# A change to a kernel

A Trainium2 kernel in raw Bass. Each change is traced through the code before it is run; then its result is given, and at the end why.

## The inputs

From the reference program:

~~~python
kernel_name = 'mk_adj_resnorm_d2_adj_r2_647bff'
_drawn_inputs = setup_inputs
def setup_inputs(seed: int=0):
    np.random.seed(seed)
    _w = jnp.asarray
    def _rec_inputs():
        import jax
        import jax.numpy as jnp
        _gk = jax.random.key(seed)
        x = -0.0002928 + 1 * jax.random.normal(jax.random.fold_in(_gk, 1), (2048, 512), jnp.float32)
        _w = (1.0 + jnp.arange(2048, dtype=jnp.float32)) ** (-0.5)
        _w = _w / _w.mean()
        _pij = jnp.clip(0.0078125 * _w[:, None] * _w[None, :], 0.0, 1.0)
        _a = jax.random.uniform(jax.random.fold_in(_gk, 2), (2048, 2048)) < _pij
        _af = _a.astype(jnp.float32)
        adj = _af
        return (x, adj)
    x, adj = _rec_inputs()
    def _L0_gnn_setup():
        import jax, jax.numpy as jnp
        import numpy as np
        N = 2048
        D_IN = 512
        H = 16
        DH = D_IN // H
        ALPHA = 0.2
        MASK_VAL = -65500.0
        key = jax.random.key(seed)
        ks = jax.random.split(key, 7)
        x = jax.random.normal(ks[0], (N, D_IN), dtype=jnp.float32)
        adj = jax.random.randint(ks[1], (N, N), 0, 2).astype(jnp.float32)
        s = 1.0 / np.sqrt(D_IN)
        W_seq = jax.random.normal(ks[2], (D_IN, D_IN), dtype=jnp.float32) * s
        a1 = jax.random.normal(ks[3], (DH,), dtype=jnp.float32) / np.sqrt(DH)
        a2 = jax.random.normal(ks[4], (DH,), dtype=jnp.float32) / np.sqrt(DH)
        W_out = jax.random.normal(ks[5], (D_IN, D_IN), dtype=jnp.float32) * s
        b_out = jax.random.normal(ks[6], (D_IN,), dtype=jnp.float32) * 0.01
        return {'x': x, 'adj': adj, 'W_seq': W_seq, 'a1': a1, 'a2': a2, 'W_out': W_out, 'b_out': b_out}
    _L0_gnn_all = _L0_gnn_setup()
    _L0_gnn_in = {k: v for k, v in _L0_gnn_all.items() if k in ('W_seq', 'a1', 'a2', 'W_out', 'b_out')}
    del _L0_gnn_all
    def _L1_gnn_setup():
        import jax, jax.numpy as jnp
        import numpy as np
        N = 4096
        D = 512
        def adjacent_mat(adj):
            adj = adj + jnp.eye(adj.shape[0], dtype=adj.dtype)
            deg = jnp.sum(adj, axis=1)
            dinv = jnp.where(deg > 0, deg ** (-0.5), 0.0).astype(adj.dtype)
            return dinv[:, None] * adj * dinv[None, :]
        key = jax.random.key(seed)
        k1, k2 = jax.random.split(key)
        x = jax.random.normal(k1, (N, D), dtype=jnp.float32)
        Coefficient2 = 1e-08 * jnp.ones((N, N), dtype=jnp.float32)
        A = jax.random.uniform(k2, (N, N), dtype=jnp.float32)
        return {'x': x, 'Coefficient2': Coefficient2, 'A': A}
    _L1_gnn_all = _L1_gnn_setup()
    _L1_gnn_in = {k: v for k, v in _L1_gnn_all.items() if k in ()}
    del _L1_gnn_all
    return {'x': x, 'adj': adj, 'L0_gnn_W_seq': _L0_gnn_in['W_seq'], 'L0_gnn_a1': _L0_gnn_in['a1'], 'L0_gnn_a2': _L0_gnn_in['a2'], 'L0_gnn_W_out': _L0_gnn_in['W_out'], 'L0_gnn_b_out': _L0_gnn_in['b_out']}
def setup_inputs(seed=0):
    import zlib
    import numpy as np
    out = dict(_drawn_inputs(seed))
    spreads = {}
    factors = {}
    for name, (base, spread) in spreads.items():
        noise = np.random.default_rng([zlib.crc32(name.encode()), seed]).standard_normal(out[name].shape)
        drawn = base * np.exp(spread * noise) if base else spread * noise
        out[name] = jnp.asarray(drawn.astype(out[name].dtype))
    for name, factor in factors.items():
        out[name] = (out[name] * factor).astype(out[name].dtype)
    return out
~~~

## The kernel

This version passes the check below. Parts that the changes do not touch are left out, as marked.

~~~python
import numpy as np
import concourse.bass as bass
from concourse import mybir
from contextlib import ExitStack
def gat_then_normalised_adjacency(nc, x, adj, w_seq, a1, a2, w_out, b_out, x_t, adj_t, adj_p, adj_tp, out, s1_rows, seq_copy):
    f32, bf16, f16 = mybir.dt.float32, mybir.dt.bfloat16, mybir.dt.float16
    i8, i32, f8 = mybir.dt.int8, mybir.dt.int32, mybir.dt.float8e4
    ALU, ACT, AX = mybir.AluOpType, mybir.ActivationFunctionType, mybir.AxisListType
    P = 128
    N, D = x.shape
    NT = N // P
    H = 16
    DH = D // H
    DV = DH + 1
    KC = D // P
# ... lines 16 to 23 left out
    CLAMP = 20.0
    NG = 16
    NQ = 4
    NE = 4
    NS = 4
    NC = 4
    NP = 6
# ... lines 31 to 55 stand in the diff
            return ctx.enter_context(nc.sbuf_tensor(name, shape, dt))
        def sem(name):
            return ctx.enter_context(nc.semaphore(name))
        MT = sb("MT", [P, NT, N], i8)
        MT8 = MT[:, :, :].bitcast(f8)
        MT32 = MT[:, :, :].bitcast(i32)
        SEQ = sb("SEQ", [P, NT, H, DV], f32)
        X1 = SEQ[:, :, :, :].rearrange("p t h d -> p t (h d)")
        RG = sb("RG", [P, 8192], f32)
        adj_f = RG[:, :].rearrange("p (u n) -> p u n", u=NA)
        G32 = RG[:, :].bitcast(i32).rearrange("p (s n) -> p s n", s=NG)
        G8 = RG[:, :].bitcast(f8).rearrange("p (s n) -> p s n", s=NG)
        XH = RG[:, :].bitcast(f16).rearrange("p (l t d) -> p l t d", l=2, t=NT)
        RZ = sb("RZ", [P, 8192], f32)
        ZH = RZ[:, :].bitcast(f16).rearrange("p (l t d) -> p l t d", l=2, t=NT)
        Z = RZ[:, 0:2048].bitcast(i8).rearrange("p (s n) -> p s n", s=NZ)
        Z32 = RZ[:, 0:2048].bitcast(i32).rearrange("p (s n) -> p s n", s=NZ)
        ZD = RZ[:, 2048:3072].bitcast(i8).rearrange("p (s n) -> p s n", s=2)
        ZD32 = RZ[:, 2048:3072].bitcast(i32).rearrange("p (s n) -> p s n", s=2)
        S1B = [RZ[:, 6144:8192], RZ[:, 4096:6144]]
        WS = RZ[:, 4096:6144].rearrange("p (k d) -> p k d", k=KC)
        WO = RZ[:, 6144:8192].rearrange("p (k d) -> p k d", k=KC)
# ... lines 78 to 95 stand in the diff
        S2P = RP[:, :].bitcast(bf16).rearrange("p (u t i) -> p u t i", u=NP, t=NT)
        S2Q = RQ[:, :].bitcast(bf16).rearrange("p (u t i) -> p u t i", u=NQ, t=NT)
        def panel(t):
            if t < NQ:
                return S2Q[:, t]
            if t < NQ + NP:
                return S2P[:, t - NQ]
# ... lines 103 to 109 stand in the diff
        id2 = sb("id2", [P, P], bf16)
        mone = sb("mone", [P, 1], f32)
        ones = sb("ones", [P, P], bf16)
        TAB = sb("TAB", [P, 5, H, NT], f32)
        S1, S2, EE, FF, RHO = (TAB[:, i] for i in range(5))
        VC = sb("VC", [P, 3, H], f32)
        VM, C2, N2 = (VC[:, i, :] for i in range(3))
        RV = sb("RV", [P, H], f32)
        red = sb("red", [P, 2, 3 * HH], f32)
        TOPS = sb("TOPS", [3 * HH, 2], f32)
        TOPB = sb("TOPB", [3 * HH, 2, P], f32)
        LONE = sb("LONE", [P, NT], bf16)
        LONES = sb("LONES", [P, 1], bf16)
        WID = sb("WID", [P, 4], f32)
# ... lines 124 to 126 left out
        CS = sb("CS", [P, NT], f32)
        ROW = sb("ROW", [P, NT], f32)
        DINV = sb("DINV", [P, NT], f32)
# ... lines 130 to 135 left out
        vps = sb("vps", [P, 2], f32)
        rstd = sb("rstd", [P, 2], f32)
        mhalf = sb("mhalf", [P, NT], f32)
        PS = ctx.enter_context(nc.psum_tensor("bank", [P, 8, 512], f32))
        pb = [PS[:, i, :] for i in range(8)]
        consts = sem("consts")
        wseq_in = [sem(f"wseq_in{k}") for k in range(KC)]
# ... lines 143 to 149 stand in the diff
        x_in = [sem(f"x_in{g}") for g in range(NT // GT)]
        adj_in = [sem(f"adj_in{u}") for u in range(NA)]
        seq_ps = sem("seq_ps")
        seq_sb = sem("seq_sb")
        products_done = sem("products_done")
        s_sb = sem("s_sb")
        adjb_done = sem("adjb_done")
        dve = sem("dve_step")
# ... lines 158 to 182 left out
        s1T_ps = sem("s1T_ps")
        s1T_sb = sem("s1T_sb")
        s1_stored = sem("s1_stored")
# ... lines 186 to 188 left out
        s1b_in = [sem(f"s1b_in{u}") for u in range(2)]
        v2_ready = sem("v2_ready")
        hi_ready = sem("hi_ready")
        pn_ready = sem("pn_ready")
        z_ready = sem("z_ready")
        zd_ready = sem("zd_ready")
        g_ready = sem("g_ready")
        g_used = sem("g_used")
        banks_free = sem("banks_free")
        low_sb = sem("low_sb")
        hid_done = sem("hid_done")
        deg_done = sem("deg_done")
# ... lines 201 to 231 left out
        class Steps:
            def __init__(self, s):
                self.s, self.n, self.made = s, 0, 0
            def mark(self, ins):
                ins.then_inc(self.s, 1)
                self.n = self.n + 1
                self.made = self.made + 1
            def wait(self, eng):
                eng.wait_ge(self.s, self.n)
            def enter(self, i, start, per):
                self.base, self.start, self.per, self.made = self.n, start, per, 0
                self.n = i * per + (self.base - start * per)
            def leave(self, end):
                assert self.made == self.per
# ... lines 246 to 259 stand in the diff
        def _(sp):
            def load_x(g):
                sp.dma_start(XT[g], x_t[:, g * GT * P:(g + 1) * GT * P].rearrange("(k p) i -> p k i", p=P)).then_inc(x_in[g], 16)
            def load_adj(t):
                if t >= NA:
                    sp.wait_ge(adjb_done, t - NA + 1)
                sp.dma_start(adj_f[:, t % NA, :], adj_t[t * P:(t + 1) * P, :]).then_inc(adj_in[t % NA], 16)
            def load_s1(h, q):
# ... lines 268 to 275 stand in the diff
                             SEQ[:, ts, e * HH:(e + 1) * HH, :]).then_inc(seq_stored, 16)
            sp.dma_start(XT[0][:, :, 0:P], x_t[:, 0:P].rearrange("(k p) i -> p k i", p=P)).then_inc(x0_in, 16)
            for k in range(KC):
                sp.dma_start(WS[:, k, 0:DD], w_seq[k * P:(k + 1) * P, 0:DD]).then_inc(wseq_in[k], 16)
            sp.dma_start(XT[0][:, :, P:GT * P], x_t[:, P:GT * P].rearrange("(k p) i -> p k i", p=P)).then_inc(x_in[0], 16)
            for i, a in enumerate((a1, a2)):
                sp.dma_start(AV[:, i, :], a.rearrange("(o d) -> o d", o=1).broadcast_to([P, DH])).then_inc(a_in, 16)
            for g in range(1, GT):
# ... lines 284 to 286 left out
            for t in range(GT - 1, NT):
                if t == 11:
                    store_s1(0)
                if t == 12:
                    sp.wait_ge(s1_stored, 16)
                    for q in range(NS):
                        load_s1(0, q)
                load_adj(t)
            sp.wait_ge(seq_ps, 2 * NT)
            for q in range(NS):
                load_s1(1, q)
            for q in range(NC):
                sp.wait_ge(g_ready, 3 * q + 1)
# ... lines 300 to 306 stand in the diff
                        sp.wait_ge(s1_stored, 32)
# ... lines 308 to 314 stand in the diff
                sp.dma_start(WO[:, k, :], w_out[k * P:(k + 1) * P, :]).then_inc(wout_in, 16)
            sp.dma_start(BB, b_out.rearrange("(o d) -> o d", o=1).broadcast_to([P, D])).then_inc(bb_in, 16)
            def load_xr(t, u):
                sp.dma_start(xr[:, u, :], x[DS(t * P, P), :]).then_inc(xr_in[u], 16)
            def general_loads():
                sp.wait_ge(hid_done, H)
                sp.wait_ge(g_used, H * NT + NG)
                sp.dma_start(SEQ[:, :, :, :].rearrange("p t h d -> p (t h d)"), seq_copy[:, :]).then_inc(gen_seq_in, 16)
                with sp.Fori(0, H) as h:
# ... lines 324 to 423 left out
        def _(pe):
            mm, tr = nc.tensor.matmul, nc.tensor.transpose
            pe.wait_ge(consts, 5)
            def seq_product(n):
# ... lines 428 to 432 left out
                if e == 0 and t >= GT and t % GT == 0:
                    pe.wait_ge(x_in[t // GT], 16)
                if n == NT:
                    pe.wait_ge(wseq2_in, 16)
                if n >= 4:
                    pe.wait_ge(seq_sb, n - 3)
                for k in range(KC):
                    if n == 0:
                        pe.wait_ge(wseq_in[k], 16)
# ... lines 442 to 457 stand in the diff
            def spread_tops(e, bank):
                pe.wait_ge(top_sb, e + 1)
# ... lines 460 to 521 stand in the diff
                    pe.wait_ge(gen_diag, h + 1)
                    for k in range(4):
                        last = mm(pb[k][:, :], onesf, WT[:, k * 512:(k + 1) * 512], start=True, stop=True)
                    last.then_inc(gen_s2_ps, 1)
                    with pe.Fori(0, NT) as t:
                        pe.wait_ge(gen_exp, h * NT + t + 1)
                        for j in range(NT):
                            last = tr(pb[j // 4][:, (j % 4) * P:(j % 4 + 1) * P], SCO[:, j * P:(j + 1) * P], idf[:, :])
                        last.then_inc(gen_wt_ps, 1)
                        pe.wait_ge(gen_wt_sb, h * NT + t + 1)
                        for j in range(NT):
                            last = mm(pb[4][:, 0:DV], WT[:, j * P:(j + 1) * P],
# ... lines 534 to 541 left out
            def hid_transpose(t, ks):
                if t >= 2:
                    pe.wait_ge(hT_sb, t + 1)
                for k in ks:
                    last = tr(pb[t % 2][:, k * P:(k + 1) * P], X1[:, t, k * P:(k + 1) * P], idf[:, :])
                last.then_inc(hT_ps, 1)
            def out_product(t, ks):
# ... lines 549 to 551 left out
                for k in ks:
                    last = mm(pb[2 + t % 2][:, :], hT[:, t % 2, k * P:(k + 1) * P], WO[:, k, :], start=(k == 0), stop=(k == KC - 1))
                if ks[-1] == KC - 1:
                    last.then_inc(o_ps, 1)
            def y_part(j):
                pe.wait_ge(xl_done, j + 1)
                for i in range(NE):
                    for l in range(2):
                        last = mm(pb[NQ + i][:, :], S2Q[:, i, j, :], XH[:, l, j, :],
# ... lines 561 to 582 left out
            def y_product(t):
# ... lines 584 to 586 left out
                for j in range(NT):
                    for l in range(2):
                        last = mm(pb[(t + NQ) % 8][:, :], panel(t)[:, j, :], XH[:, l, j, :],
                                  start=(j == 0 and l == 0), stop=(j == NT - 1 and l == 1))
                last.then_inc(y_ps, 1)
            def o_product(t, js):
# ... lines 593 to 596 left out
                for j in js:
                    if t == 0:
                        pe.wait_ge(yv_done, j + 1)
                    for l in range(2):
                        last = mm(pb[(t + NQ) % 8][:, :], MT8[:, j, t * P:(t + 1) * P], ZH[:, l, j, :],
# ... lines 602 to 614 left out
        def _(sc):
            A = nc.scalar.activation
            def cast_adj(t):
                sc.wait_ge(adj_in[t % NA], (t // NA) * 16 + 16)
                A(MT8[:, t, :], adj_f[:, t % NA, :], ACT.Copy, saturate=False, accum_out=CS[:, t:t + 1]).then_inc(adjb_done, 1)
            def move_seq(n):
# ... lines 621 to 631 stand in the diff
                A(FF[:, hs], EE[:, hs], ACT.Exp, scale=SLOPE).then_inc(act, 1)
                A(RHO[:, hs], RHO[:, hs], ACT.Exp, scale=1.0 - SLOPE).then_inc(act, 1)
                sc.wait_ge(act, 2 * e + 2)
                A(EE[:, hs], EE[:, hs], ACT.Exp).then_inc(texp_out, 1)
            def high_operands(h):
                sc.wait_ge(v2_ready, h * 2 + 2)
                if h >= 2:
# ... lines 639 to 680 stand in the diff
                if t >= 2:
                    sc.wait_ge(o_ps, t - 1)
                A(hT[:, t % 2, lo * P:hi * P], pb[t % 2][:, lo * P:hi * P], ACT.Copy).then_inc(hT_sb, 1)
            def elu_exp(t):
                sc.wait_ge(v_added, t + 1)
                A(ee[:, t % 2, :], vv[:, t % 2, :], ACT.Exp).then_inc(ex_done, 1)
            def high_x(t):
                sc.wait_ge(x1_done, t + 1)
                A(XH[:, 0, t, :], X1[:, t, 0:D], ACT.Copy, scale=DSX[:, t:t + 1]).then_inc(xh_done, 1)
# ... lines 690 to 725 left out
        def _(ve):
# ... lines 727 to 736 left out
            def tops_of_rows(e):
                ve.wait_ge(vm_done, (e + 1) * NT)
                own.mark(V.tensor_reduce(red[:, e, 0:HH], VMT.rearrange("p t h -> p h t")[:, e * HH:(e + 1) * HH, :], AX.X, ALU.max))
                ve.wait_ge(s_sb, (e + 1) * NT)
                own.mark(V.tensor_reduce(red[:, e, HH:2 * HH], half(e, S2), AX.X, ALU.max))
                own.wait(ve)
                own.mark(V.tensor_scalar(half(e, S2), half(e, S2), -1.0, None, ALU.mult))
                own.wait(ve)
                V.tensor_reduce(red[:, e, 2 * HH:3 * HH], half(e, S2), AX.X, ALU.max).then_inc(red_done, 1)
            def tops(e, bank):
                ve.wait_ge(red_ps, e + 1)
                own.mark(V.tensor_reduce(TOPS[:, e:e + 1], bank[0:3 * HH, 0:P], AX.X, ALU.max))
                own.wait(ve)
# ... lines 750 to 757 stand in the diff
                own.mark(V.scalar_tensor_tensor(half(e, EE), half(e, S2), -1.0, c2b, ALU.mult, ALU.subtract))
                own.mark(V.tensor_tensor(half(e, RHO), half(e, S1), c2b, ALU.add))
                own.mark(V.tensor_scalar(half(e, VM), half(e, VM), 1e-30, None, ALU.max))
                own.wait(ve)
                V.tensor_scalar(half(e, RHO), half(e, RHO), -CLAMP, CLAMP, ALU.max, ALU.min).then_inc(texp_in, 1)
                own.mark(V.tensor_copy(SEQ[:, :, e * HH:(e + 1) * HH, DH], half(e, VM).unsqueeze(1).broadcast_to([P, NT, HH])))
                own.mark(V.reciprocal(half(e, RV), half(e, VM)))
                own.wait(ve)
                own.mark(V.tensor_scalar(half(e, RV), half(e, RV), TOP, None, ALU.mult))
            def tables(e):
                own.wait(ve)
                rvb = half(e, RV).unsqueeze(2).broadcast_to([P, HH, NT])
                ve.wait_ge(texp_out, e + 1)
                own.mark(V.tensor_tensor(half(e, EE), half(e, EE), rvb, ALU.mult))
                own.mark(V.tensor_tensor(half(e, FF), half(e, FF), rvb, ALU.mult))
                own.wait(ve)
                V.memset(RD[:, :], 1.0).then_inc(tabs_done, 1)
            def prep(h):
                own.wait(ve)
                for e, tab in enumerate((EE, FF)):
# ... lines 778 to 792 stand in the diff
            def add_sums(h):
                own.wait(ve)
                own.mark(V.scalar_tensor_tensor(ND, TN[:, :, 0, :], TINY, ND, ALU.add, ALU.add))
                own.wait(ve)
                own.mark(V.memset(TB[:, :, IB - 1, 0:DV], 0.0))
            def norms(h):
                own.wait(ve)
                own.mark(V.reciprocal(RD[:, :], ND[:, :, DH]))
            def hidden_head(h):
                if h % HH == 0:
                    ve.wait_ge(seq_stored, 16 * NC * (h // HH + 1))
                own.wait(ve)
# ... lines 805 to 856 stand in the diff
                    tops_of_rows(0)
                if n == PE_TR:
# ... lines 859 to 882 stand in the diff
                own.mark(V.tensor_reduce(WID[:, 0:1], RV[:, :], AX.X, ALU.max))
                own.wait(ve)
                own.mark(V.tensor_scalar(WID[:, 1:2], WID[:, 0:1], SPREAD, None, ALU.is_gt))
                own.wait(ve)
# ... lines 887 to 897 stand in the diff
            V.tensor_scalar(DSX[:, :], DINV[:, :], XS, None, ALU.mult).then_inc(dscale, 1)
            V.tensor_scalar(DSZ[:, :], DINV[:, :], 0.5 / XS * ZS, None, ALU.mult).then_inc(dscale, 1)
            ve.wait_ge(dscale, 2)
            att_head(H - 1)
            whole_sums(H - 1)
            scale_sums(H - 1)
            add_sums(H - 1)
            norms(H - 1)
            hidden_head(H - 1)
# ... lines 907 to 1029 left out
~~~

## The check

Each version is built for the chip and then run in the instruction-level simulator with its race detector on. The run must end, and the outputs must be finite and agree with the reference within bounds. A version can fail by a data race, a semaphore race, a deadlock, NaN or inf, wrong values, a read of memory that it has not written, or a refusal by the build. The simulator fills memory that was never written with NaN and refuses most reads of bytes that still belong to an earlier tile.

## Change 1, to the kernel above

~~~diff
--- before.py
+++ after.py
@@ -31,25 +31,28 @@
     LAG = 5
     NZ = 4
     OWN = (1, 4, 6, 9, 12, 14)
-    NV = NT - len(OWN)
     IB = 4
     NB = NT // IB
-    CW = 3 * DV
-    WW = 4 * DV
     HH = H // 2
     DD = D // 2
     SEQ_BANK = (0, 1, 4, 5)
-    ROW_BANK = (2, 3, 2, 3, 2, 3, 6, 7)
     CAST_AT = (4, 7, 10, 12, 13, 15, 16, 17, 19, 20, 22, 23, 24, 26, 27, 29)
-    PE_TR, PE_TOP = 19, 21
-    EXP_AT, HIGH_AT = 22, 25
-    LONE_AT = 128
-    ACTZ = [j for j in range(NT) if j not in OWN]
+    PE_S1, PE_TR, PE_TOP = 18, 18, 20
+    EXP_AT, HIGH_AT = 23, 26
+    EARLY_G = {28: 0, 30: 1}
+    EARLY_Z = {27: 2, 30: 3}
+    ROW_HEAD, LONE_HEAD = 2, 5
+    LONE_AT = 500
+    OWNS = ((0, 1, 4, 6, 9, 12, 14),) + (OWN,) * (H - 1)
+    ACTS = [[j for j in range(NT) if j not in o] for o in OWNS]
+    ZBASE = [sum(len(a) for a in ACTS[:h]) for h in range(H + 1)]
+    DBASE = [sum(len(o) for o in OWNS[:h]) for h in range(H + 1)]
+    ZTILES = [h * NT + j for h in range(H) for j in ACTS[h]]
     NA = 4
     GT = 4
     AT_PREP, AT_EVAC, AT_HIGH, AT_LOW, AT_HID = 4, 7, 8, 11, 13
     AT_LOWS = 9
-    assert WW * (IB - 1) + CW <= 512 and 2 * NB == 8
+    assert (4 * (IB - 1) + 3) * (DV + 1) <= 512 and 2 * NB == 8
     ctx = ExitStack()
     with ctx:
         def sb(name, shape, dt):
@@ -78,18 +81,20 @@
         wk = RZ[:, 0:4096].rearrange("p (b u d) -> p b u d", b=4, u=2)
         hT, xr, vv, ee = wk[:, 0], wk[:, 1], wk[:, 2], wk[:, 3]
         rr = RZ[:, 4096:5120].rearrange("p (u d) -> p u d", u=2)
-        PNB = 2 * NT * 6 * DV
+        PNW = NT * 6 * (DV + 1) // 2
         RP = sb("RP", [P, 3 * NT * P], f32)
-        assert PNB // 2 + NT * 5 * DV <= 3 * NT * P
-        PN = RP[:, 0:PNB // 2].bitcast(f16).rearrange("p (u t c d) -> p u t c d", u=2, t=NT, c=6)
-        o = PNB // 2
+        def operands(h):
+            w = DV + 1 if h == ROW_HEAD else DV
+            o = (h % 2) * PNW
+            return RP[:, o:o + NT * 3 * w].bitcast(f16).rearrange("p (t c d) -> p t c d", t=NT, c=6)
+        o = 2 * PNW
         TN = RP[:, o:o + 2 * NT * DV].rearrange("p (t c d) -> p t c d", t=NT, c=2)
         TB = TN.rearrange("p (b i) c d -> p b i (c d)", i=IB)
         ND = TN[:, :, 1, :]
         o += 2 * NT * DV
         V2 = RP[:, o:o + NT * 2 * DV].rearrange("p (t e d) -> p t e d", t=NT, e=2)
         RQ = sb("RQ", [P, NQ * NT * P // 2], f32)
-        VMT = RP[:, 5280:5280 + NT * H].rearrange("p (t h) -> p t h", t=NT)
+        VMT = RP[:, o + NT * 2 * DV:o + NT * 2 * DV + NT * H].rearrange("p (t h) -> p t h", t=NT)
         XT = [m.rearrange("p (k i) -> p k i", k=KC)
               for m in (RZ[:, 0:2048], RZ[:, 2048:4096], RQ[:, 0:2048], RQ[:, 2048:4096])]
         PRD = RP[:, 2048:3072].rearrange("p (u e h d) -> p u e h d", u=2, e=2, h=HH)
@@ -103,7 +108,7 @@
             return S2Q[:, t - NQ - NP] if t < 2 * NQ + NP else S2P[:, t - 2 * NQ - NP]
         W5 = sb("W5", [P, 4, D], f32)
         BB = W5[:, 0, :]
-        s1T = W5[0:HH, :, :].rearrange("p k d -> p (k d)")
+        s1T = W5[:, 1, 0:2 * P].rearrange("p (e q) -> p e q", e=2)
         yw = W5[:, 2:4, :]
         idf = sb("idf", [P, P], f32)
         idb = sb("idb", [P, P], bf16)
@@ -143,7 +148,8 @@
         wseq2_in = sem("wseq2_in")
         x0_in = sem("x0_in")
         a_in = sem("a_in")
-        row_ps = sem("row_ps")
+        low_row_sb = sem("low_row_sb")
+        lone_ps = sem("lone_ps")
         row_sb = sem("row_sb")
         lone_done = sem("lone_done")
         vc_done = sem("vc_done")
@@ -246,14 +252,16 @@
                 self.n = self.base + (end - self.start) * self.per
         block = ctx.enter_context(nc.Block())
         DS = bass.ds
-        def wide_sums(u):
-            return PS[:, u * NB:(u + 1) * NB, 0:(IB - 1) * WW].rearrange("p b (i e c) -> p b i e c", i=IB - 1, e=2)[:, :, :, 0, :]
-        def narrow_sums(u):
-            return PS[:, u * NB:(u + 1) * NB, (IB - 1) * WW:(IB - 1) * WW + 2 * DV]
-        def wide_lows(u):
-            return PS[:, u * NB:(u + 1) * NB, 0:(IB - 1) * WW].rearrange("p b (i e c) -> p b i e c", i=IB - 1, e=2)[:, :, :, 1, :]
-        def narrow_lows(u):
-            return PS[:, u * NB:(u + 1) * NB, (IB - 1) * WW + 2 * DV:(IB - 1) * WW + 3 * DV]
+        def wide(h, e):
+            d = DV + 1 if h == ROW_HEAD else DV
+            u = h % 2
+            v = PS[:, u * NB:(u + 1) * NB, 0:(IB - 1) * 4 * d]
+            return v.rearrange("p b (i e c) -> p b i e c", i=IB - 1, e=2)[:, :, :, e, :]
+        def narrow(h, lo, hi):
+            d = DV + 1 if h == ROW_HEAD else DV
+            u = h % 2
+            o = (IB - 1) * 4 * d
+            return PS[:, u * NB:(u + 1) * NB, o + lo * d:o + hi * d]
         def rows(m):
             return m.rearrange("p (b i) d -> p b i d", i=IB)
         @block.sync
@@ -268,8 +276,8 @@
                 i = slice(q * (N // NS), (q + 1) * (N // NS))
                 sp.dma_start(S1B[h % 2][:, i], s1_rows[h:h + 1, i].broadcast_to([P, N // NS])).then_inc(s1b_in[h % 2], 16)
             def store_s1(e):
-                sp.wait_ge(s1T_sb, (e + 1) * KC)
-                sp.dma_start(s1_rows[e * HH:(e + 1) * HH, :], s1T).then_inc(s1_stored, 16)
+                sp.wait_ge(s1T_sb, e + 1)
+                sp.dma_start(s1_rows.rearrange("h (t p) -> (h t) p", p=P)[e * P:(e + 1) * P, :], s1T[:, e, :]).then_inc(s1_stored, 16)
             def store_seq(e, q):
                 ts = slice(q * (NT // NC), (q + 1) * (NT // NC))
                 sp.dma_start(seq_copy.rearrange("p (t h d) -> p t h d", t=NT, h=H)[:, ts, e * HH:(e + 1) * HH, :],
@@ -300,7 +308,7 @@
                 store_seq(0, q)
             store_s1(1)
             for h in range(2, H):
-                sp.wait_ge(z_ready, (h - 1) * NV)
+                sp.wait_ge(z_ready, ZBASE[h - 1])
                 for q in range(NS):
                     sp.wait_ge(g_ready, (h - 1) * NT + 3 * q)
                     if h == HH:
@@ -308,7 +316,7 @@
                     load_s1(h, q)
                     if h == 3:
                         store_seq(1, q)
-            sp.wait_ge(z_ready, (H - 1) * NV)
+            sp.wait_ge(z_ready, ZBASE[H - 1])
             sp.wait_ge(g_ready, (H - 1) * NT)
             for k in range(KC):
                 sp.wait_ge(g_ready, (H - 1) * NT + 3 * k)
@@ -442,16 +450,9 @@
                     last = mm(pb[SEQ_BANK[n % 4]][:, 0:DD], XT[t // GT][:, k, (t % GT) * P:(t % GT + 1) * P],
                               WS[:, k, e * DD:(e + 1) * DD], start=(k == 0), stop=(k == KC - 1))
                 last.then_inc(seq_ps, 1)
-            def score_row(n):
-                t, e, g = n % NT, n // NT, n // GT
-                pe.wait_ge(s_sb, n + 1)
-                if g >= 2 and t % GT == 0:
-                    pe.wait_ge(s1T_sb, g - 1)
-                if g == 6:
-                    pe.wait_ge(vc_done, 1)
-                last = tr(pb[ROW_BANK[g]][0:HH, (t % GT) * P:(t % GT + 1) * P], S1[:, e * HH:(e + 1) * HH, t], idf[:, :])
-                if t % GT == GT - 1:
-                    last.then_inc(s1T_ps, 1)
+            def score_rows(e, bank):
+                pe.wait_ge(s_sb, (e + 1) * NT)
+                tr(bank[:, 0:P], S1[:, e * HH:(e + 1) * HH, :].rearrange("p h t -> p (h t)"), idf[:, :]).then_inc(s1T_ps, 1)
             def turn_tops(e, bank):
                 pe.wait_ge(red_done, e + 1)
                 tr(bank[0:3 * HH, 0:P], red[:, e, :], idf[:, :]).then_inc(red_ps, 1)
@@ -460,62 +461,55 @@
                 mm(bank[:, 0:3 * HH], TOPB[:, e, :], idf[0:3 * HH, 0:3 * HH], start=True, stop=True).then_inc(top_ps, 1)
             for n in range(2 * NT):
                 seq_product(n)
-                if n >= 3:
-                    score_row(n - 3)
+                if n == PE_S1:
+                    score_rows(0, pb[2])
                 if n == PE_TR:
                     turn_tops(0, pb[6])
                 if n == PE_TOP:
                     spread_tops(0, pb[7])
             pe.sem_inc(g_used, NG)
-            pe.wait_ge(seq_sb, 2 * NT - 1)
-            for j in range(NT):
-                pe.wait_ge(adjb_done, j + 1)
-                for i in range(NT):
-                    last = mm(pb[4][:, i:i + 1], MT8[:, j, i * P:(i + 1) * P], ones[:, 0:1], start=(j == 0 and i == 0),
-                              stop=(j == NT - 1), skip_group_check=True)
-            last.then_inc(row_ps, 1)
+            pe.wait_ge(seq_sb, 2 * NT - 2)
             def second_half(j):
-                if j == 3:
-                    for n in range(2 * NT - 3, 2 * NT):
-                        score_row(n)
-                if j == 6:
+                if j == 5:
                     pe.wait_ge(seq_sb, 2 * NT)
-                    pe.wait_ge(row_sb, 1)
+                    score_rows(1, pb[6])
                     turn_tops(1, pb[4])
-                if j == 10:
-                    pe.wait_ge(lone_done, 1)
-                    mm(pb[5][:, LONE_AT:LONE_AT + 1], ones[:, :], LONES[:, :], start=True, stop=True)
+                if j == 9:
                     spread_tops(1, pb[5])
             for h in range(H):
                 u = h % 2
                 pe.wait_ge(pn_ready, h + 1)
-                if h == 0:
-                    pe.wait_ge(s1T_sb, KC + 2)
                 if h == 1:
-                    pe.wait_ge(s1T_sb, 2 * KC)
+                    pe.wait_ge(s1T_sb, 2)
                     pe.wait_ge(vc_done, 2)
                 if h >= 2:
                     pe.wait_ge(banks_free, 2 * h - 2)
                 for j in range(NT):
                     s = (h * NT + j) % NG
                     pe.wait_ge(g_ready, h * NT + (j + 1))
-                    high, low, edge = (PN[:, u, j, c:c + 2, :].rearrange("p c d -> p (c d)") for c in (0, 2, 4))
-                    both = PN[:, u, j, 0:4, :].rearrange("p c d -> p (c d)")
+                    d = DV + 1 if h == ROW_HEAD else DV
+                    pn = operands(h)[:, j, :, :]
+                    high, low, edge = (pn[:, c:c + 2, :].rearrange("p c d -> p (c d)") for c in (0, 2, 4))
+                    both = pn[:, 0:4, :].rearrange("p c d -> p (c d)")
                     for i in range(NT):
-                        bank, c = pb[u * NB + i // IB], (i % IB) * WW
+                        bank, c = pb[u * NB + i // IB], (i % IB) * 4 * d
                         step, mask = G8[:, s, i * P:(i + 1) * P], MT8[:, j, i * P:(i + 1) * P]
                         ends = dict(stop=(j == NT - 1), skip_group_check=True)
                         if i % IB < IB - 1:
-                            mm(bank[:, c:c + WW], step, both, start=(j == 0 and i % IB == 0), **ends)
-                            last = mm(bank[:, c:c + WW].rearrange("p (e c d) -> p e c d", e=2, c=2)[:, :, 1, :], mask,
-                                      PN[:, u, j, 4:6, :], start=False, **ends)
+                            mm(bank[:, c:c + 4 * d], step, both, start=(j == 0 and i % IB == 0), **ends)
+                            last = mm(bank[:, c:c + 4 * d].rearrange("p (e c d) -> p e c d", e=2, c=2)[:, :, 1, :], mask,
+                                      pn[:, 4:6, :], start=False, **ends)
                         else:
-                            mm(bank[:, c:c + 2 * DV], step, high, start=False, **ends)
-                            mm(bank[:, c:c + 2 * DV], step, low, start=False, **ends)
-                            last = mm(bank[:, c + DV:c + 3 * DV], mask, edge, start=False, **ends)
+                            mm(bank[:, c:c + 2 * d], step, high, start=False, **ends)
+                            mm(bank[:, c:c + 2 * d], step, low, start=False, **ends)
+                            last = mm(bank[:, c + d:c + 3 * d], mask, edge, start=False, **ends)
                     last.then_inc(g_used, 1)
                     if h == 0:
                         second_half(j)
+                if h == LONE_HEAD:
+                    pe.wait_ge(lone_done, 1)
+                    mm(pb[2 * NB - 1][:, LONE_AT:LONE_AT + 1], ones[:, :], LONES[:, :], start=False, stop=True,
+                       skip_group_check=True).then_inc(lone_ps, 1)
             def general_products():
                 pe.wait_ge(gen_seq_in, 16)
                 with pe.Fori(0, H) as h:
@@ -621,11 +615,9 @@
                 t, e = n % NT, n // NT
                 sc.wait_ge(seq_ps, n + 1)
                 A(SEQ[:, t, e * HH:(e + 1) * HH, 0:DH], pb[SEQ_BANK[n % 4]][:, 0:DD].rearrange("p (h d) -> p h d", d=DH), ACT.Copy).then_inc(seq_sb, 1)
-            def move_s1(g):
-                sc.wait_ge(s1T_ps, g + 1)
-                if g == KC:
-                    sc.wait_ge(s1_stored, 16)
-                A(s1T[:, (g % KC) * 512:(g % KC + 1) * 512], pb[ROW_BANK[g]][0:HH, :], ACT.Copy).then_inc(s1T_sb, 1)
+            def move_s1(e, bank):
+                sc.wait_ge(s1T_ps, e + 1)
+                A(s1T[:, e, :], bank[:, 0:P], ACT.Copy).then_inc(s1T_sb, 1)
             def exponentials(e):
                 hs = slice(e * HH, (e + 1) * HH)
                 sc.wait_ge(texp_in, e + 1)
@@ -639,42 +631,51 @@
                     sc.wait_ge(g_used, NG + (h - 1) * NT)
                 if h == 1:
                     sc.wait_ge(s_sb, 2 * NT)
-                A(PN[:, h % 2, :, 0:5:4, :], V2[:, :, :, :], ACT.Copy).then_inc(hi_ready, 1)
+                A(operands(h)[:, :, 0:5:4, 0:DV], V2[:, :, :, :], ACT.Copy).then_inc(hi_ready, 1)
+            def low_sums(h):
+                sc.wait_ge(g_used, NG + (h + 1) * NT)
+                if h >= 1:
+                    sc.wait_ge(hid_done, h)
+                if h == LONE_HEAD:
+                    sc.wait_ge(lone_ps, 1)
+                if h == ROW_HEAD:
+                    for c in range(2):
+                        A(TB[:, :, 0:IB - 1, c * DV:(c + 1) * DV], wide(h, 1)[:, :, :, c * (DV + 1):c * (DV + 1) + DV], ACT.Copy).then_inc(low_row_sb, 1)
+                    A(TB[:, :, IB - 1, DV:2 * DV], narrow(h, 2, 3)[:, :, 0:DV], ACT.Copy).then_inc(low_sb, 2)
+                else:
+                    A(TB[:, :, 0:IB - 1, :], wide(h, 1), ACT.Copy).then_inc(low_sb, 1)
+                    A(TB[:, :, IB - 1, DV:2 * DV], narrow(h, 2, 3), ACT.Copy).then_inc(low_sb, 1)
+            def step(h, j):
+                u, m = h % 2, ZBASE[h] + ACTS[h].index(j)
+                if j == ACTS[h][0]:
+                    sc.wait_ge(s1b_in[u], (h // 2 + 1) * 16 * NS)
+                if m >= NZ:
+                    sc.wait_ge(g_ready, ZTILES[m - NZ] + 1)
+                A(Z[:, m % NZ, :], S1B[u], ACT.Sign, bias=S2[:, h, j:j + 1], scale=-1.0).then_inc(z_ready, 1)
             for n in range(2 * NT):
                 move_seq(n)
-                if n % GT == 3 and n > GT:
-                    move_s1((n - 7) // GT)
+                if n == PE_S1 + 1:
+                    move_s1(0, pb[2])
                 if n == EXP_AT:
                     exponentials(0)
                 if n == HIGH_AT:
                     high_operands(0)
                 if n in CAST_AT:
                     cast_adj(CAST_AT.index(n))
-            def low_sums(h):
-                sc.wait_ge(g_used, NG + (h + 1) * NT)
-                if h >= 1:
-                    sc.wait_ge(hid_done, h)
-                A(TB[:, :, 0:IB - 1, :], wide_lows(h % 2), ACT.Copy).then_inc(low_sb, 1)
-                A(TB[:, :, IB - 1, DV:2 * DV], narrow_lows(h % 2), ACT.Copy).then_inc(low_sb, 1)
-            def att_head(h):
-                u = h % 2
-                sc.wait_ge(s1b_in[u], (h // 2 + 1) * 16 * NS)
+                if n in EARLY_Z:
+                    step(0, EARLY_Z[n])
+            for h in range(H):
                 for j in range(NT):
-                    if j in ACTZ:
-                        m = h * NV + ACTZ.index(j)
-                        if m >= NZ:
-                            sc.wait_ge(g_ready, (m - NZ) // NV * NT + ACTZ[(m - NZ) % NV] + 1)
-                        A(Z[:, m % NZ, :], S1B[u], ACT.Sign, bias=S2[:, h, j:j + 1], scale=-1.0).then_inc(z_ready, 1)
+                    if j in ACTS[h] and not (h == 0 and j in EARLY_Z.values()):
+                        step(h, j)
                     if j == AT_HIGH and h < H - 1:
                         high_operands(h + 1)
                     if j == AT_LOWS and h > 0:
                         low_sums(h - 1)
-                    if h == 0 and j == 9:
-                        move_s1(2 * KC - 1)
+                    if h == 0 and j == 7:
+                        move_s1(1, pb[6])
                     if h == 0 and j == 15:
                         exponentials(1)
-            for h in range(H):
-                att_head(h)
             low_sums(H - 1)
             def move_hT(t, lo=0, hi=KC, n=None):
                 sc.wait_ge(hT_ps, t + 3 if n is None else n)
@@ -750,8 +751,6 @@
                 V.tensor_copy(TOPB[:, e, :], TOPS[:, e:e + 1].broadcast_to([3 * HH, P])).then_inc(top_sb, 1)
             def exponents(e, bank):
                 ve.wait_ge(top_ps, e + 1)
-                if e == 1:
-                    own.mark(V.tensor_copy(WID[:, 3:4], bank[:, LONE_AT:LONE_AT + 1]))
                 V.tensor_copy(VC[:, :, e * HH:(e + 1) * HH], bank[:, 0:3 * HH].rearrange("p (c h) -> p c h", c=3)).then_inc(vc_done, 1)
                 ve.wait_ge(vc_done, e + 1)
                 c2b = half(e, C2).unsqueeze(2).broadcast_to([P, HH, NT])
@@ -778,15 +777,47 @@
                     V.tensor_tensor(V2[:, :, e, :], SEQ[:, :, h, :], tab[:, h, :].unsqueeze(2).broadcast_to([P, NT, DV]),
                                     ALU.mult).then_inc(v2_ready, 1)
             def low_operands(h):
-                u = h % 2
+                pn = operands(h)
                 ve.wait_ge(hi_ready, h + 1)
-                own.mark(V.tensor_tensor(PN[:, u, :, 2:6:3, :], V2[:, :, :, :], PN[:, u, :, 0:5:4, :], ALU.subtract))
-                own.wait(ve)
-                V.tensor_scalar(PN[:, u, :, 1:4:2, :], PN[:, u, :, 4:6, :], -1.0, None, ALU.mult).then_inc(pn_ready, 1)
+                if h == ROW_HEAD:
+                    own.mark(V.memset(pn[:, :, :, DV], 0.0))
+                    own.wait(ve)
+                    own.mark(V.memset(pn[:, :, 4, DV], 1.0))
+                own.mark(V.tensor_tensor(pn[:, :, 2:6:3, 0:DV], V2[:, :, :, :], pn[:, :, 0:5:4, 0:DV], ALU.subtract))
+                own.wait(ve)
+                V.tensor_scalar(pn[:, :, 1:4:2, 0:DV], pn[:, :, 4:6, 0:DV], -1.0, None, ALU.mult).then_inc(pn_ready, 1)
             def whole_sums(h):
                 ve.wait_ge(low_sb, 2 * h + 2)
-                V.tensor_tensor(TB[:, :, 0:IB - 1, :], TB[:, :, 0:IB - 1, :], wide_sums(h % 2), ALU.add).then_inc(banks_free, 1)
-                V.tensor_tensor(TB[:, :, IB - 1, :], TB[:, :, IB - 1, :], narrow_sums(h % 2), ALU.add).then_inc(banks_free, 1)
+                if h == ROW_HEAD:
+                    ve.wait_ge(low_row_sb, 2)
+                    d = DV + 1
+                    degrees(h)
+                    for c in range(2):
+                        cs = slice(c * DV, (c + 1) * DV)
+                        own.mark(V.tensor_tensor(TB[:, :, 0:IB - 1, cs], TB[:, :, 0:IB - 1, cs], wide(h, 0)[:, :, :, c * d:c * d + DV], ALU.add))
+                        own.mark(V.tensor_tensor(TB[:, :, IB - 1, cs], TB[:, :, IB - 1, cs], narrow(h, c, c + 1)[:, :, 0:DV], ALU.add))
+                    own.wait(ve)
+                    ve.sem_inc(banks_free, 2)
+                else:
+                    V.tensor_tensor(TB[:, :, 0:IB - 1, :], TB[:, :, 0:IB - 1, :], wide(h, 0), ALU.add).then_inc(banks_free, 1)
+                    V.tensor_tensor(TB[:, :, IB - 1, :], TB[:, :, IB - 1, :], narrow(h, 0, 2), ALU.add).then_inc(banks_free, 1)
+            def degrees(h):
+                r = ROW.rearrange("p (b i) -> p b i", i=IB)
+                at = (DV + 1) + DV
+                V.tensor_copy(r[:, :, 0:IB - 1], wide(h, 0)[:, :, :, at]).then_inc(row_sb, 1)
+                V.tensor_copy(r[:, :, IB - 1], narrow(h, 1, 2)[:, :, DV]).then_inc(row_sb, 1)
+            def lone_nodes():
+                ve.wait_ge(row_sb, 2)
+                own.mark(V.tensor_scalar(LONE[:, :], ROW[:, :], 0.0, None, ALU.is_equal))
+                own.mark(V.tensor_tensor(DINV[:, :], ROW[:, :], CS[:, :], ALU.add))
+                own.wait(ve)
+                V.tensor_reduce(LONES[:, :], LONE[:, :], AX.X, ALU.max).then_inc(lone_done, 1)
+                own.mark(V.tensor_scalar(ROW[:, :], DINV[:, :], 0.5, 1.0, ALU.mult, ALU.add))
+                own.wait(ve)
+                V.tensor_scalar(DINV[:, :], ROW[:, :], 1e-30, None, ALU.max).then_inc(deg_done, 1)
+            def count_lone():
+                ve.wait_ge(lone_ps, 1)
+                own.mark(V.tensor_copy(WID[:, 3:4], pb[2 * NB - 1][:, LONE_AT:LONE_AT + 1]))
             def scale_sums(h):
                 ve.wait_ge(banks_free, 2 * h + 2)
                 own.mark(V.tensor_tensor(TN[:, :, 0, :], TN[:, :, 0, :], RHO[:, h, :].unsqueeze(2).broadcast_to([P, NT, DV]), ALU.mult))
@@ -805,52 +836,61 @@
                 V.scalar_tensor_tensor(X1[:, :, h * DH:(h + 1) * DH], ND[:, :, 0:DH],
                                        VM[:, h:h + 1], RD[:, :].unsqueeze(2).broadcast_to([P, NT, DH]),
                                        ALU.mult, ALU.mult).then_inc(hid_done, 1)
+            def own_step(h, j):
+                u, m = h % 2, DBASE[h] + OWNS[h].index(j)
+                if j == OWNS[h][0]:
+                    ve.wait_ge(s1b_in[u], (h // 2 + 1) * 16 * NS)
+                if h == 0:
+                    ve.wait_ge(seq_ps, NT + 2 * GT)
+                V.tensor_scalar(ZD[:, m % 2, :], S1B[u], S2[:, h, j:j + 1], -1.0, ALU.is_gt, ALU.mult).then_inc(zd_ready, 1)
+            def masked(h, j):
+                s = (h * NT + j) % NG
+                if h == 0:
+                    ve.wait_ge(adjb_done, NT - NA + 1 + j * NA // NG)
+                ve.wait_ge(g_used, h * NT + (j + 1))
+                if j in ACTS[h]:
+                    m = ZBASE[h] + ACTS[h].index(j)
+                    ve.wait_ge(z_ready, m + 1)
+                    V.tensor_tensor(G32[:, s, :], Z32[:, m % NZ, :], MT32[:, j, :], ALU.bitwise_and).then_inc(g_ready, 1)
+                else:
+                    m = DBASE[h] + OWNS[h].index(j)
+                    ve.wait_ge(zd_ready, m + 1)
+                    V.tensor_tensor(G32[:, s, :], ZD32[:, m % 2, :], MT32[:, j, :], ALU.bitwise_and).then_inc(g_ready, 1)
+            def att_tile(h, j):
+                if j == 0 and 0 in OWNS[h]:
+                    own_step(h, 0)
+                if j + 1 in OWNS[h]:
+                    own_step(h, j + 1)
+                masked(h, j)
+                if h == LONE_HEAD + 1 and j == AT_EVAC + 1:
+                    count_lone()
+                if h > 0 and j == AT_EVAC + 1:
+                    whole_sums(h - 1)
+                if h > 0 and j == AT_EVAC + 2:
+                    scale_sums(h - 1)
+                    add_sums(h - 1)
+                if h > 0 and j == AT_EVAC + 3:
+                    norms(h - 1)
+                if j == AT_PREP and h < H - 1:
+                    prep(h + 1)
+                if j == AT_LOW and h < H - 1:
+                    low_operands(h + 1)
+                if h > 0 and j == AT_HID:
+                    hidden_head(h - 1)
+                if h == 0 and j == 3:
+                    tops_of_rows(1)
+                if h == 0 and j == 9:
+                    tops(1, pb[4])
+                if h == 0 and j == 13:
+                    exponents(1, pb[5])
+                if h == 1 and j == 3:
+                    tables(1)
+                if h == ROW_HEAD + 1 and j == NT - 1:
+                    lone_nodes()
             def att_head(h):
-                u = h % 2
-                ve.wait_ge(s1b_in[u], (h // 2 + 1) * 16 * NS)
-                def own_step(m):
-                    V.tensor_scalar(ZD[:, (h * len(OWN) + m) % 2, :], S1B[u], S2[:, h, OWN[m]:OWN[m] + 1], -1.0,
-                                    ALU.is_gt, ALU.mult).then_inc(zd_ready, 1)
                 for j in range(NT):
-                    s = (h * NT + j) % NG
-                    if j + 1 in OWN:
-                        own_step(OWN.index(j + 1))
-                    if h == 0:
-                        ve.wait_ge(adjb_done, NT - NA + 1 + j * NA // NG)
-                    ve.wait_ge(g_used, h * NT + (j + 1))
-                    if j in ACTZ:
-                        m = h * NV + ACTZ.index(j)
-                        ve.wait_ge(z_ready, m + 1)
-                        V.tensor_tensor(G32[:, s, :], Z32[:, m % NZ, :], MT32[:, j, :], ALU.bitwise_and).then_inc(g_ready, 1)
-                    else:
-                        m = h * len(OWN) + OWN.index(j)
-                        ve.wait_ge(zd_ready, m + 1)
-                        V.tensor_tensor(G32[:, s, :], ZD32[:, m % 2, :], MT32[:, j, :], ALU.bitwise_and).then_inc(g_ready, 1)
-                    if h > 0 and j == AT_EVAC + 1:
-                        whole_sums(h - 1)
-                    if h > 0 and j == AT_EVAC + 2:
-                        scale_sums(h - 1)
-                        add_sums(h - 1)
-                    if h > 0 and j == AT_EVAC + 3:
-                        norms(h - 1)
-                    if j == AT_PREP and h < H - 1:
-                        prep(h + 1)
-                    if j == AT_LOW and h < H - 1:
-                        low_operands(h + 1)
-                    if h > 0 and j == AT_HID:
-                        hidden_head(h - 1)
-                    if h == 0 and j == 2:
-                        tops_of_rows(1)
-                    if h == 0 and j == 10:
-                        tops(1, pb[4])
-                    if h == 0 and j == 3:
-                        degrees()
-                    if h == 0 and j == 5:
-                        lone_nodes()
-                    if h == 0 and j == 14:
-                        exponents(1, pb[5])
-                    if h == 1 and j == 3:
-                        tables(1)
+                    if not (h == 0 and j in EARLY_G.values()):
+                        att_tile(h, j)
             for n in range(2 * NT):
                 scores(n)
                 if n == NT - 1:
@@ -859,24 +899,14 @@
                     tops(0, pb[6])
                 if n == PE_TOP:
                     exponents(0, pb[7])
-                if n == EXP_AT + 1:
+                if n == EXP_AT:
                     tables(0)
                     own.mark(V.memset(TB[:, :, IB - 1, 0:DV], 0.0))
                     prep(0)
-                if n == HIGH_AT + 2:
+                if n == HIGH_AT + 1:
                     low_operands(0)
-            def degrees():
-                ve.wait_ge(row_ps, 1)
-                V.tensor_copy(ROW[:, :], pb[4][:, 0:NT]).then_inc(row_sb, 1)
-            def lone_nodes():
-                ve.wait_ge(row_sb, 1)
-                own.mark(V.tensor_scalar(LONE[:, :], ROW[:, :], 0.0, None, ALU.is_equal))
-                own.mark(V.tensor_tensor(DINV[:, :], ROW[:, :], CS[:, :], ALU.add))
-                own.wait(ve)
-                V.tensor_reduce(LONES[:, :], LONE[:, :], AX.X, ALU.max).then_inc(lone_done, 1)
-                own.mark(V.tensor_scalar(ROW[:, :], DINV[:, :], 0.5, 1.0, ALU.mult, ALU.add))
-                own.wait(ve)
-                V.tensor_scalar(DINV[:, :], ROW[:, :], 1e-30, None, ALU.max).then_inc(deg_done, 1)
+                if n in EARLY_G:
+                    att_tile(0, EARLY_G[n])
             def choose_path():
                 own.mark(V.tensor_tensor(RV[:, :], C2, N2, ALU.add))
                 own.wait(ve)
@@ -887,11 +917,10 @@
                 own.mark(V.tensor_tensor(WID[:, 2:3], WID[:, 3:4], WID[:, 1:2], ALU.add))
                 own.wait(ve)
                 V.tensor_scalar(FLAG[:, :], WID[:, 2:3], 0.0, None, ALU.is_gt).then_inc(flag_ready, 1)
-            for h in range(2):
+            for h in range(H - 1):
                 att_head(h)
-            choose_path()
-            for h in range(2, H - 1):
-                att_head(h)
+                if h == LONE_HEAD + 1:
+                    choose_path()
             ve.wait_ge(pow_done, 1)
             own.mark(V.scalar_tensor_tensor(DINV[:, :], ROW[:, :], 0.0, DINV[:, :], ALU.is_gt, ALU.mult))
             own.wait(ve)
~~~

### Trace

1. Hunks in order.
   - Constants: CW and WW go. PE_S1=18, EXP_AT=23, HIGH_AT=26, EARLY_G, EARLY_Z, ROW_HEAD=2, LONE_HEAD=5, LONE_AT=500. OWNS and ACTS become per-head, with bases ZBASE and DBASE.
   - Buffers: `operands(h)` replaces PN in RP; TN, V2 and VMT shift; s1T becomes W5[:,1,0:256].
   - Semaphores: row_ps goes; low_row_sb and lone_ps come.
   - PSUM views: `wide` and `narrow`, with d=34 for head 2 and 33 otherwise.
   - SP: store_s1 in 128-row form; z_ready thresholds from ZBASE.
   - PE: one score transpose per half (pb[2], pb[6]); the degree matmuls go; a lone matmul into pb[7].
   - ScalarE: move_s1, low_sums, early `step`.
   - DVE: low_operands, whole_sums, degrees, lone_nodes, count_lone, early att_tile, later choose_path.

2. RP layout. PNW=16·6·34/2=1632. Even heads start at 0, using 1584 columns (1632 for head 2); odd heads start at 1632 and end at 3216. TN is 3264–4320, V2 4320–5376, VMT 5376–5632, inside 6144. Of these, PRD at 2048–3072 overlaps only the odd operands, and high_operands(1) waits `s_sb, 2 * NT`. Head 2 overwrites head 0's operands after `g_used, NG + (h - 1) * NT` = 32, which is all of head 0. Closed.

3. Score rows. S1 half e is [P,8,16], 128 adjacent columns; the fp32 transpose gives row h·16+t, column p. `"h (t p) -> (h t) p"` sends that row to node t·128+p of head h, which is the layout load_s1 reads. PE waits s_sb 16 or 32. ScalarE copies after s1T_ps, and SP stores after s1T_sb e+1. The halves have separate s1T slots, so the dropped s1_stored wait is not needed. BB (slot 0) and yw (slots 2, 3) do not meet slot 1.

4. Can head 0 overwrite pb[2] before move_s1(0) has read it? The direct s1T_sb wait is gone. PE's first tile waits g_ready 1. That tile's own_step waited s1b_in[0] 64, those loads followed s1_stored 16, and that store waited s1T_sb 1. The chain is complete. For pb[0] and pb[1], seq_sb 30 covers n=28 and 29; banks 4 and 5 are touched only after seq_sb 32 at j=5. Head 1 waits s1T_sb 2 for pb[6] and vc_done 2 for pb[4] and pb[5]. Closed.

5. Early DVE tiles. At n=28, own_step(0,0) and own_step(0,1) write ZD slots 0 and 1, RZ 2048–3072, which lie in XT[1]. `seq_ps, NT + 2 * GT` = 24 means products 0–23 are done, so t=0..7 of both halves are consumed. masked(0,0) needs adjb_done 13, so adj tile 12, the last in RG quarter 0, is cast (ScalarE n=24). Tile 1 has the same bound and the same quarter. ScalarE's early Z slots lie in XT[0], and move_seq(27) waited seq_ps 28.

6. Is there a cycle in the early tiles? DVE at n=28 waits g_used ≥ 1, given by `pe.sem_inc(g_used, NG)` after product 31. That product needs seq_sb 28, that is, ScalarE's move_seq(27). ScalarE up to there needs texp_in (DVE n=20), v2_ready 2 (DVE n=23) and red/top traffic from n=15 to 20, all before DVE n=28. step(0,2) follows move_seq(27) and needs s1b_in[0]; SP stores at t=11 once s1T_sb is 1 (ScalarE n=19), loads at t=12, and needs only earlier casts. No cycle.

7. Head 0 second half. DVE tops_of_rows(1) at j=3; PE turn_tops at j=5, needing g_ready 6; ScalarE move_s1(1) at j=7, after steps 2, 3, 5 and 7; DVE tops at j=9; PE spread at j=9; DVE exponents at j=13; ScalarE exponentials after step 15. Every producer precedes its waiter's dependants.

8. Ring counts. ACTS[0] = 2,3,5,7,8,10,11,13,15: nine tiles, then ten per head. Early z_ready order 2, 3 agrees with m=0, 1. Reuse of Z slot m waits for ZTILES[m-4]+1, the exact consumer. ZD parities: head 0 ends with m=6 in slot 0; head 1 starts with m=7 in slot 1, last read at j=12. SP's load_s1(h) waits ZBASE[h-1], all ScalarE reads of head h-2, and g_ready (h-1)·16 for DVE's reads.

9. Degree column. In head 2, low_operands zeroes column 33 in all six parts, waits, sets part 4 to 1, and an own.wait stands before the instruction that raises pn_ready. The wide mask matmul adds parts 4 and 5 into blocks 1 and 3, so the row sum is at 34+33=67, the code's `at`. In the narrow slot the edge lands on blocks 1 and 2; `narrow(h, 1, 2)[:, :, DV]` is the sum. Top column: 15·34=510, within 512. Values are 1.0 times the mask in fp32, exact. The operand AP has three free dims, as many as before.

10. Head 2 evacuation. ScalarE makes three copies with low_row_sb 1, 1 and low_sb 2; DVE waits low_sb 6 and low_row_sb 2. `then_inc(low_sb, 2)` on a compute instruction is a question: the Trainium skill's short list says compute semaphores step by 1, and every other printed compute then_inc is 1. Whether the builder enforces it is not shown, so this stays a risk, not a finding. DVE marks four adds, waits, and does `sem_inc(banks_free, 2)`, keeping 2h+2. The degree copies raise row_sb instead, but precede the marked adds on DVE's strict FIFO queue, and PE's head 4 waits banks_free 6.

11. Lone nodes. row_sb 2 precedes lone_nodes at head 3, j=15; ROW, DINV and LONES are written before lone_done and deg_done. The waiter behind pow_done is left out; deg_done comes long before DVE waits pow_done. PE's lone matmul after head 5 writes pb[7] column 500; head 5 ends at 495. `start=False` is safe: head 5's start in that bank cleared the bits of the whole bank, and column 500 was not written since, so it overwrites. Both ScalarE low_sums(5) and DVE wait lone_ps, so PE's write is ordered before both reads.

12. Do the two reads of pb[7] meet? count_lone at head 6, j=8 runs before whole_sums(5) waits low_sb. low_sums(5) reads banks 4–7 after the same lone_ps. Nothing orders these reads. The Trainium skill (PSUM) lists read against read in one bank and quadrant as a collision on the chip. Both only read, so no value depends on the order, and the DVE access is one column per partition while ScalarE begins at bank 4. If the detector counts unordered reads of one bank, this fails as a bank conflict; for ordinary race rules it is harmless. It is left as the main risk.

13. choose_path after head 6: count_lone's copy is marked and own.wait precedes its use; RV was last needed by tables(1) in head 1. Its flag consumers are left out, but the printed general branch starts after the heads.

14. Weighing. Counts, layouts, waits and values agree. Two residual risks: the unordered pair of reads of pb[7], and the increment of 2. The riskiest new access that closes is the early G write over adj_f, closed by `adjb_done, NT - NA + 1`. The forecast is a pass, with a bank conflict as the leading alternative.

Verdict before the run: it passes the check (chance of passing: 70 in 100).

### Result

The version failed with a data race.

~~~text
PsumBankConflict: PSUM bank conflict (core 0): DVE READ(bank) and the earlier Activation READ(bank) both use PSUM bank 7, partitions 0-31, and nothing orders them: the earlier instruction is Activation instruction #142 and engine DVE is only synchronized with Activation instructions through #139.
Prior Instruction I-12151 : ACT Activation out=[dt.float32@RP_set+3495:[[6144, 128], [264, 4], [1, 33]]] in=[dt.float32@bank_set+2510:[[4096, 128], [512, 4], [1, 33]], 0, 1, 0] func=ActivationFunctionType.Copy  update:S[low_sb]++1
Current Instruction I-13325 : DVE TensorCopy wait:S[lone_ps]>=1 out=[dt.float32@WID_set+3:[[4, 128], [1, 1]]] in=[dt.float32@bank_set+4084:[[4096, 128], [1, 1]]]  update:S[dve_step]++1
~~~

## Trying a fix

Step 12 named this pair: Activation #142, the second copy of `low_sums(5)`, and DVE's `count_lone` at column 500 of PSUM bank 7. `lone_ps` releases both. DVE must wait for `low_sb` 12 before its read, which must stay before the `banks_free` increments of `whole_sums(5)`.

~~~diff
--- before.py
+++ after.py
@@ -817,4 +817,5 @@
                 V.tensor_scalar(DINV[:, :], ROW[:, :], 1e-30, None, ALU.max).then_inc(deg_done, 1)
             def count_lone():
+                ve.wait_ge(low_sb, 2 * LONE_HEAD + 2)
                 ve.wait_ge(lone_ps, 1)
                 own.mark(V.tensor_copy(WID[:, 3:4], pb[2 * NB - 1][:, LONE_AT:LONE_AT + 1]))
~~~

Each head adds 2 to `low_sb`, head 2 included, so 12 means that both copies of `low_sums(5)` have finished. `whole_sums(5)` waits for the same count directly afterwards, so no new cycle arises. The count is still read before `banks_free` reaches 12, which PE's head 7 awaits. The remaining risk is a fault after head 6, around the moved `choose_path` or in left-out consumers, which the first stop hid. A pass is the likelier outcome. Chance of passing: 86 in 100.

The patched version passed the check.

The run confirms that waiting for `low_sb` 12 cures the fault; the patched version was not run on a chip. The wait gives up only the overlap of `count_lone`'s one-column copy with `low_sums(5)`, since `whole_sums(5)` waits for the same count next. Calling `count_lone` inside `whole_sums(5)`, between that wait and the first add, would give the same order. The moved `choose_path` passed in this run too.

## Why change 1 failed

The PSUM page of the Trainium skill states the rule: two engines on one bank and quadrant at once collide, reads against reads included, and colliding reads mostly return wrong data. The chip could thus return wrong data if the two reads overlap in time.

Before the change, DVE copied the lone count out of `pb[5]` in head 0, and PE's head 1 refilled that bank only after `vc_done` 2, so ScalarE's next read there came later.

The trace in hindsight. Step 12 found the exact pair and the missing order: "Nothing orders these reads." It then went wrong with "Both only read, so no value depends on the order", for a collision on the chip can change what a read returns, and the check counts the unordered pair as a data race. The remark that "ScalarE begins at bank 4" did not help either, since nothing ties the time of its bank 7 part to the DVE read.

Step 14 then ranked the unordered pair as a residual risk and forecast a pass. The printed code had settled it: `low_sb` is waited only after the read, in `whole_sums`.

Step 10's doubt about `then_inc(low_sb, 2)` came to nothing in the check: the patched version keeps it.

To carry over. When a change adds a read of a PSUM bank that another engine also reads, find a wait ordering the two reads: a shared wait on the writer's semaphore orders neither, and two reads in one bank and quadrant count as a conflict.
